# Transformer decoder layer: self-attention, context attention, int8-quantised FFN with outlier correction

A Trainium2 kernel in raw Bass, and a series of changes to it. Each change is traced through the code, then its result is given.

Phase 1 walks 16 groups of two batches through layer norm, a QKV projection on fp16 high and low parts, and 32-head attention, in twelve slots per group, and stores the context in DRAM. Phase 2 runs 34 software-pipelined bodies, n = 0 to 33: body n projects batch n, normalises batch n - 1, and finishes attention and the third layer norm's coefficients for batch n - 2. It also keeps in colsq the running elementwise maximum of the squared rows. Phase 3 quantises each normalised row, multiplies by the integer weights, adds the residual, and repairs the output if outlier columns were found. Each engine runs its own instruction stream, and counted semaphores with thresholds computed from g, s or n order the shared SBUF and PSUM buffers.

## The inputs

The reference program's inputs, by name, type and shape:

~~~text
x: float32 [32, 128, 1024]
ctx_4096: float32 [32, 128, 1024]
L0_attn_attn_qkvw: float32 [1024, 3072]
L0_attn_attn_qkvb: float32 [3072]
L0_attn_attn_ow: float32 [1024, 1024]
L0_attn_attn_ob: float32 [1024]
L0_ffn_weight: float32 [1024, 1024]
L0_ffn_bias: float32 [1024]
~~~

## The kernel

This version passes the check below. Parts that the changes do not touch are left out, as marked.

~~~python
from contextlib import ExitStack
import concourse.bass as bass
from concourse import mybir
F32 = mybir.dt.float32
F16 = mybir.dt.float16
I32 = mybir.dt.int32
ALU = mybir.AluOpType
ACT = mybir.ActivationFunctionType
AX = mybir.AxisListType
ABSMAX = bass.bass_isa.ReduceOp.absmax
P = 128
NBATCH, S, H = 32, 128, 1024
HEADS = 32
HD = H // HEADS
KT = H // P
GB = 2
NG = NBATCH // GB
GT = GB * S
QUADS = HEADS // 4
CW = 256
NC_QKV = 3 * H // CW
V_CHUNK = 2 * H // CW
HI, LO = 0, 1
PRODUCTS = ((HI, HI), (LO, HI), (HI, LO))
LN_EPS = 1e-5
XN_SCALE = 64.0
TOP = 2.0 ** 14
TINY = 2.0 ** -60
RSQRT_SEED = float(0x5F3759DF)
EXPONENT_BITS = 0x7F800000
ATT_SCALE = float(HD) ** -0.5
OUTLIER = 6.0
STACK = 3 * HD
STACK_INC = 4 * 16
SLOTS = 4 + QUADS
def wait(eng, sem, value):
    if isinstance(value, int) and value <= 0:
        return
    eng.wait_ge(sem, value)
def settle(eng, shared):
    eng.sem_inc(shared["settled"], 1)
class Steps:
    def __init__(self, eng, sem, base=0):
        self.eng, self.sem, self.base, self.n = eng, sem, base, 0
    def __call__(self, ins):
        ins.then_inc(self.sem, 1)
        self.n += 1
        self.eng.wait_ge(self.sem, self.base + self.n)
def rsqrt_newton(v, step, var, eps_var, y, tmp, after):
    step(v.tensor_scalar(eps_var, var, LN_EPS, None, ALU.add))
    step(v.tensor_scalar(y.bitcast(I32), eps_var.bitcast(I32), -0.5, RSQRT_SEED, ALU.mult, ALU.add))
    for n in range(3):
        step(v.tensor_tensor(tmp, y, y, ALU.mult))
        step(v.scalar_tensor_tensor(out=tmp, in0=tmp, scalar=-0.5, in1=eps_var, op0=ALU.mult, op1=ALU.mult))
        ins = v.scalar_tensor_tensor(out=y, in0=tmp, scalar=1.5, in1=y, op0=ALU.add, op1=ALU.mult)
        step(ins) if n < 2 else after(ins)
RSQRT_STEPS = 11
def phase1(nc, sb, pb, sem, dram, shared):
# ... lines 59 to 124 left out
    pT_evac = sem("pT_evac")
    pv_ready = sem("pv_ready")
    ctx_hi = sem("ctx_hi")
    ctx_lo = sem("ctx_lo")
    ctx_out = sem("ctx_out")
    order = list(range(V_CHUNK, NC_QKV)) + [c for i in range(4) for c in (i, 4 + i)]
    at = {c: n for n, c in enumerate(order)}
    early = 4
    late = {s: order[early + s] for s in range(len(order) - early)}
    def s_quad(g, s, first):
        if s >= 6:
            return g, s - 6
        return (g - 1, s + 6) if s < 2 and not first else None
    def t_quad(g, s, first):
        if s >= 7:
            return g, s - 7
        return (g - 1, s + 5) if s < 3 and not first else None
    def c_quad(g, s, first):
        if s >= 8:
            return g, s - 8
        return (g - 1, s + 4) if s < 4 and not first else None
    def sp_chunk(sp, n):
        c = order[n]
        if n >= 2:
            sp.wait_ge(w_lo, n - 1)
            sp.wait_ge(w_hi, n - 1)
        sp.dma_start(stage[:, n % 2, :, :], w_d[:, c * CW:(c + 1) * CW].rearrange("(k p) n -> p k n", p=P)
                     ).then_inc(w_in[n % 2], 16)
    def sp_x(sp, g):
        sp.dma_start(xg[:, :, :], x_d[bass.ds(g * GB, GB)].rearrange("b s h -> s b h")).then_inc(x_in, 16)
# ... lines 155 to 181 left out
    def sp_ctx(sp, g):
        sp.wait_ge(ctx_lo, 8 * (g + 1))
        settle(sp, shared)
        sp.wait_ge(ctx_hi, 8 * (g + 1))
        settle(sp, shared)
        for b in range(GB):
            sp.dma_start(ctx_d[bass.ds(g * GB + b, 1)].rearrange("a p c k s -> p (a c) k s"),
                         cT[:, b, :, :, :]).then_inc(ctx_out, 16)
    def sync(sp):
        sp_x(sp, 0)
        sp_chunk(sp, 0)
        with nc.allow_non_contiguous_dma(reason="3072 biases, once"):
            sp.dma_start(bcol[:, :], b_d.rearrange("(j p) -> p j", p=P)).then_inc(bias_in, 16)
        sp.dma_start(vbias[:, :], b_d[2 * H:3 * H].rearrange("(a n) -> a n", a=1).to_broadcast([P, H])
# ... lines 196 to 198 left out
        def group(g, par, first=False, last=False):
            for s in range(SLOTS):
                sp_slot(sp, g, par, s, first, last)
        group(0, 0, first=True)
        with sp.Fori(0, NG // 2 - 1) as i:
            group(2 * i + 1, 1)
            group(2 * i + 2, 0)
        group(NG - 1, 1, last=True)
        sp_ctx(sp, NG - 1)
        sp.wait_ge(ctx_out, 32 * NG)
        settle(sp, shared)
    def gpsimd(po):
        po.wait_ge(b_absmax, 1)
        nc.gpsimd.partition_all_reduce(bmax[:, 1, :], bmax[:, 0, :], P, ABSMAX).then_inc(b_allmax, 1)
        def chunk(n):
            c = order[n]
            po.wait_ge(w_absmax, n + 1)
            nc.gpsimd.partition_all_reduce(wmax[:, 1, c:c + 1], wmax[:, 0, c:c + 1], P, ABSMAX
                                           ).then_inc(w_allmax, 1)
        def slot(g, par, s, first):
            if first and s in late:
                chunk(at[late[s]])
            if s_quad(g, s, first):
                gq, j = s_quad(g, s, first)
                po.wait_ge(recip_done, 8 * gq + j + 1)
                for b in range(GB):
                    nc.gpsimd.tensor_tensor(
# ... lines 226 to 230 left out
        for s in range(SLOTS):
            slot(0, 0, s, True)
        with po.Fori(0, NG // 2 - 1) as i:
            for s in range(SLOTS):
                slot(2 * i + 1, 1, s, False)
            for s in range(SLOTS):
                slot(2 * i + 2, 0, s, False)
        for s in range(SLOTS):
            slot(NG - 1, 1, s, False)
        for s in range(2):
            slot(NG, 0, s, False)
    def scalar(ac):
        def chunk(n):
            c = order[n]
            ac.wait_ge(w_scaled, n + 1)
            nc.scalar.activation(w[:, HI, :, c * CW:(c + 1) * CW], stage[:, n % 2, :, :], ACT.Copy,
                                 scale=wsc[:, 0, c:c + 1]).then_inc(w_hi, 1)
        def normalise(g):
            ac.wait_ge(ln_coef, g + 1)
            for b in range(GB):
                nc.scalar.activation(xg[:, b, :], xg[:, b, :], ACT.Identity, scale=nwt[:, 2, b:b + 1],
                                     bias=nwt[:, 3, b:b + 1]).then_inc(xn_ready, 1)
        def xt_hi(g, par, kt):
            ac.wait_ge(xT_tr, 8 * g + kt + 1)
            nc.scalar.activation(xT[par][:, HI, kt, :], xT_ps[:, :], ACT.Copy).then_inc(xT_hi, 1)
        def slot(g, par, s, first, last, tail=False):
            if c_quad(g, s, first):
                gq, j = c_quad(g, s, first)
                ac.wait_ge(pv_ready, 8 * gq + j + 1)
                wait(ac, ctx_out, 32 * gq)
                nc.scalar.activation(cT[:, :, HI, j, :], pv_ps[:, :, :], ACT.Copy, scale=vsc[:, 2:3]
                                     ).then_inc(ctx_hi, 1)
            if s_quad(g, s, first):
                gq, j = s_quad(g, s, first)
                for b in range(GB):
                    unit = 16 * gq + 2 * j + b
                    ac.wait_ge(negm_ready, unit + 1)
                    wait(ac, pT_ready, unit - 4 + 1)
                    for h in range(4):
                        ins = nc.scalar.activation(
                            probs[:, j % 2, b, h, :], sc_ps[b][:, h, :], ACT.Exp,
                            bias=negm[:, j % 2, b, h:h + 1], scale=escale[:, 0, j // 2:j // 2 + 1],
                            accum_out=sums[:, j % 2, b, h:h + 1])
                    ins.then_inc(exp_done, 1)
            if tail:
                return
            if s == 3 and not last:
                normalise(g + 1)
            if s >= 4:
                j = s - 4
                def evac(n):
                    ac.wait_ge(acc_ready, 20 * g + 4 + 2 * j + n + 1)
                    wait(ac, qk_split, 32 * g + 4 * (j - 1) + 2 * n + 2)
                    jj = n * KT + j
                    c = jj // 2
                    nc.scalar.activation(qk32[:, n, :], acc[n][:, 0:GT], ACT.Identity,
                                         scale=wsc[:, 5, c:c + 1], bias=bscaled[:, jj:jj + 1]
                                         ).then_inc(qk_evac, 1)
# ... lines 289 to 300 left out
        for s in range(SLOTS):
            slot(0, 0, s, True, False)
        with ac.Fori(0, NG // 2 - 1) as i:
            for s in range(SLOTS):
                slot(2 * i + 1, 1, s, False, False)
# ... lines 306 to 311 left out
    def vector(ve):
        v = nc.vector
        step = Steps(ve, scale_steps)
        def pow2(out, in_):
            step(v.tensor_scalar(out, in_, TINY, None, ALU.max))
            step(v.tensor_scalar(out.bitcast(I32), out.bitcast(I32), EXPONENT_BITS, None, ALU.bitwise_and))
        def chunk_max(n):
            c = order[n]
            ve.wait_ge(w_in[n % 2], 16 * (n // 2 + 1))
            v.tensor_reduce(wmax[:, 0, c:c + 1], stage[:, n % 2, :, :], AX.XY, ALU.max, apply_absolute_value=True).then_inc(w_absmax, 1)
        def chunk(n):
            c = order[n]
            def col(i):
                return wsc[:, i, c:c + 1]
# ... lines 326 to 354 left out
        def ln_batch(g, b):
            ve.wait_ge(x_in, 16 * (g + 1))
            settle(ve, shared)
            for i in range(2):
                v.bn_stats(stats[:, b, i, :], xg[:, b, 512 * i:512 * (i + 1)]).then_inc(ln_stats, 1)
# ... lines 360 to 371 left out
        def xt_lo(g, par, kt):
            ve.wait_ge(xT_hi, 8 * g + kt + 1)
            v.tensor_tensor(xT[par][:, LO, kt, :], xT_ps[:, :], xT[par][:, HI, kt, :], ALU.subtract
                            ).then_inc(xT_lo, 1)
        def slot(g, par, s, first, last, tail=False):
            if first and s in late:
                chunk_max(at[late[s]])
            if c_quad(g, s, first):
                gq, j = c_quad(g, s, first)
                ve.wait_ge(ctx_hi, 8 * gq + j + 1)
                v.scalar_tensor_tensor(out=cT[:, :, LO, j, :], in0=pv_ps[:, :, :], scalar=vsc[:, 2:3],
                                       in1=cT[:, :, HI, j, :], op0=ALU.mult, op1=ALU.subtract
                                       ).then_inc(ctx_lo, 1)
            if s_quad(g, s, first):
                gq, j = s_quad(g, s, first)
                for b in range(GB):
                    unit = 16 * gq + 2 * j + b
                    ve.wait_ge(scores_ready, unit + 1)
                    v.tensor_reduce(mx[:, j % 2, b, :], sc_ps[b][:, :, :], AX.X, ALU.max).then_inc(max_done, 1)
# ... lines 391 to 398 left out
            if s_quad(g, s, first):
                gq, j = s_quad(g, s, first)
                ve.wait_ge(exp_done, 16 * gq + 2 * j + 2)
                v.reciprocal(rsum[:, j % 2, :, :], sums[:, j % 2, :, :]).then_inc(recip_done, 1)
            def split(n):
                j = s - 4
                ve.wait_ge(qk_evac, 16 * g + 2 * j + n + 1)
                wait(ve, bounce_out[n], 32 * (8 * g + j))
                v.tensor_copy(qks[:, n, HI, :], qk32[:, n, :]).then_inc(qk_split, 1)
                ve.wait_ge(qk_split, 32 * g + 4 * j + 2 * n + 1)
                v.tensor_tensor(qks[:, n, LO, :], qk32[:, n, :], qks[:, n, HI, :], ALU.subtract
                                ).then_inc(qk_split, 1)
            if s >= 4 and not tail:
                split(0)
            if t_quad(g, s, first):
                gq, j = t_quad(g, s, first)
                wait(ve, pv_ready, 8 * gq + j)
                for b in range(GB):
                    ve.wait_ge(pT_ready, 16 * gq + 2 * j + b + 1)
                    v.tensor_copy(pT[:, b, :, :], pT_ps[b][:, :, :]).then_inc(pT_evac, 1)
            if tail:
                return
            if s >= 4:
                if not last:
                    xt_lo(g + 1, 1 - par, s - 4)
                split(1)
            else:
                b, half = s % 2, s // 2
                ve.wait_ge(acc_ready, 20 * g + s + 1)
                wait(ve, pv_ready, 8 * (g - 1))
                for i in range(2):
                    c = V_CHUNK + 2 * half + i
                    cols = slice(half * 512 + i * CW, half * 512 + (i + 1) * CW)
                    ins = v.scalar_tensor_tensor(out=vv[par][:, b, cols], in0=acc[s % 2][:, i * CW:(i + 1) * CW],
                                                 scalar=wsc[:, 2, c:c + 1], in1=vbias[:, cols],
                                                 op0=ALU.mult, op1=ALU.add)
                ins.then_inc(v_evac, 1)
            if first and s in late:
                chunk(at[late[s]])
        ve.wait_ge(bias_in, 32)
        v.tensor_reduce(bmax[:, 0, :], bcol[:, :].rearrange("p (c j) -> p c j", j=2), AX.X, ALU.max, apply_absolute_value=True
                        ).then_inc(b_absmax, 1)
        for b in range(GB):
            ln_batch(0, b)
        ln_coefs(0)
        chunk_max(0)
        for kt in range(KT):
            xt_lo(0, 0, kt)
        for n in range(early):
            if n + 1 < early:
                chunk_max(n + 1)
            chunk(n)
        for s in range(SLOTS):
            slot(0, 0, s, True, False)
        with ve.Fori(0, NG // 2 - 1) as i:
            for s in range(SLOTS):
                slot(2 * i + 1, 1, s, False, False)
# ... lines 456 to 461 left out
    def tensor(pe):
        t = nc.tensor
        def transpose_x(g, kt):
            pe.wait_ge(xn_ready, GB * (g + 1))
            wait(pe, xT_lo, 8 * g + kt)
            for b in range(GB):
                ins = t.transpose(xT_ps[:, b * S:(b + 1) * S], xg[:, b, kt * P:(kt + 1) * P], ident[:, :])
            ins.then_inc(xT_tr, 1)
# ... lines 470 to 501 left out
        def slot(g, par, s, first, last, tail=False):
            if s_quad(g, s, first):
                gq, j = s_quad(g, s, first)
                pe.wait_ge(stack_in[j % 4], STACK_INC * (2 * gq + j // 4 + 1))
                for b in range(GB):
                    wait(pe, exp_done, 16 * gq + 2 * j + b - 1)
                    tok = slice(b * S, (b + 1) * S)
                    for h in range(4):
# ... lines 510 to 517 left out
            if t_quad(g, s, first):
                gq, j = t_quad(g, s, first)
                for b in range(GB):
                    pe.wait_ge(norm_done, 16 * gq + 2 * j + b + 1)
                    wait(pe, pT_evac, 16 * gq + 2 * j + b - 1)
                    for h in range(4):
                        ins = t.transpose(pT_ps[b][:, h, :], probs[:, j % 2, b, h, :], ident[:, :])
# ... lines 525 to 529 left out
            if t_quad(g, s, first):
                gq, j = t_quad(g, s, first)
                pq = par if s >= 7 else 1 - par
                wait(pe, ctx_lo, 8 * gq + j)
                pe.wait_ge(v_evac, 4 * gq + 4)
                for b in range(GB):
                    pe.wait_ge(pT_evac, 16 * gq + 2 * j + b + 1)
                    for h in range(4):
                        head = 4 * j + h
                        ins = t.matmul(pv_ps[h * HD:(h + 1) * HD, b, :], vv[pq][:, b, head * HD:(head + 1) * HD],
                                       pT[:, b, h, :], start=True, stop=True, skip_group_check=True)
                ins.then_inc(pv_ready, 1)
        pe.wait_ge(shared["consts_ready"], shared["consts_n"])
        for kt in range(KT):
            transpose_x(0, kt)
        for s in range(SLOTS):
            slot(0, 0, s, True, False)
        with pe.Fori(0, NG // 2 - 1) as i:
            for s in range(SLOTS):
                slot(2 * i + 1, 1, s, False, False)
# ... lines 550 to 556 left out
def phase2(nc, sb, pb, sem, dram, shared):
# ... lines 558 to 560 left out
    wo = sb("wo", [P, 2, KT, H], F16)
    stage = x2[:, NBATCH - KT:, :]
    cin = [sb(f"ctxT_in{i}", [P, 2, KT, S], F16) for i in range(2)]
    xin = [sb(f"x_in{i}", [P, H], F32) for i in range(2)]
# ... lines 565 to 568 left out
    obias = sb("o_bias", [P, H], F32)
    colsq = shared["colsq"]
    probs = [sb(f"xprobs{i}", [P, S], F32) for i in range(2)]
    omax = sb("wo_max", [P, 6], F32)
# ... lines 573 to 591 left out
    c4_in = [sem(f"c4_loaded{i}") for i in range(2)]
    xb_ready = sem("x_plus_bias")
    a_ready = sem("oproj_ready")
    x1_done = sem("x1_done")
    st2_done = sem("ln2_stats_done")
    ln2_steps = sem("ln2_steps")
    coef2 = sem("ln2_coef")
    xn2_ready = sem("xn2_ready")
    t_ready = [sem(f"trans_ready{i}") for i in range(2)]
    t_evac = [sem(f"trans_evac{i}") for i in range(2)]
    c_ready = sem("sim_ready")
    max_steps = sem("sim_max_steps")
    negm_ready = sem("sim_negm")
    exp_done = sem("sim_exp")
    recip_done = sem("sim_recip")
    pn_ready = sem("sim_probs")
    d_ready = sem("context_ready")
    x2_done = sem("x2_done")
    st3_done = sem("ln3_stats_done")
    ln3_steps = sem("ln3_steps")
    coef3_ready = sem("ln3_coef")
    sq_ready = sem("squares_ready")
    colmax = sem("colmax_done")
    shared["phase2_done"] = (colmax, NBATCH)
    def bounds(n, i, par):
        if not isinstance(n, int):
            return True, True, True
        return n < NBATCH, 1 <= n <= NBATCH, n >= 2
    def rounds(eng, body):
        for n in (0, 1):
            body(n, n // 2, n % 2)
        with eng.Fori(1, NBATCH // 2) as i:
            body(2 * i, i, 0)
            body(2 * i + 1, i, 1)
        for n in (NBATCH, NBATCH + 1):
            body(n, n // 2, n % 2)
    def prev(i, par):
        return i if par else i - 1
    def sync(sp):
        entered(sp)
        sp.dma_start(stage, wo_d.rearrange("(k p) n -> p k n", p=P)).then_inc(wo_in, 16)
        sp.dma_start(obias[:, :], ob_d.rearrange("(a n) -> a n", a=1).to_broadcast([P, H])).then_inc(ob_in, 16)
        def load_cin(n, i, par):
            wait(sp, a_ready, 2 * n - 2)
            settle(sp, shared)
            sp.dma_start(cin[par][:, :, :, :], ctx_d[bass.ds(n, 1)].rearrange("a p c k s -> p (a c) k s")
                         ).then_inc(cin_in[par], 16)
# ... lines 639 to 652 left out
    def gpsimd(po):
        entered(po)
        po.wait_ge(wo_absmax, 1)
        nc.gpsimd.partition_all_reduce(omax[:, 1:2], omax[:, 0:1], P, ABSMAX).then_inc(wo_allmax, 1)
        po.wait_ge(ob_in, 16)
        def body(n, i, par):
            if not bounds(n, i, par)[0]:
                return
            po.wait_ge(x_in[par], 16 * i + 16)
            nc.gpsimd.tensor_tensor(xin[par][:, :], xin[par][:, :], obias[:, :], ALU.add).then_inc(xb_ready, 1)
        rounds(po, body)
    def scalar(ac):
        entered(ac)
        ac.wait_ge(wo_scaled, 1)
        for kt in range(KT):
            nc.scalar.activation(wo[:, HI, kt, :], stage[:, kt, :], ACT.Copy, scale=omax[:, 3:4]).then_inc(wo_hi, 1)
        def evac(n, par, use, dst):
            ac.wait_ge(t_ready[0], 2 * n - 1 + use)
            wait(ac, c_ready, n - 1)
            nc.scalar.activation(dst[:, 0:4, :], t_ps[0][:, :, :], ACT.Copy).then_inc(t_evac[0], 1)
        def body(n, i, par):
            is0, is1, is2 = bounds(n, i, par)
            if is2:
                ac.wait_ge(negm_ready, n - 1)
                nc.scalar.activation(probs[par][:, :], c_ps[:, :], ACT.Exp, bias=sm[:, 1:2], scale=float(P) ** -0.5,
                                     accum_out=sm[:, 2:3]).then_inc(exp_done, 1)
            if is1:
                ac.wait_ge(coef2, n)
                wait(ac, colmax, n - 2)
                settle(ac, shared)
                nc.scalar.activation(row[:, :], x2[:, n - 1, :], ACT.Identity, scale=nw2[:, 3:4],
                                     bias=nw2[:, 4:5]).then_inc(xn2_ready, 1)
                evac(n, par, 0, xT)
            if is2:
                ac.wait_ge(coef3_ready, n - 1)
                if is1:
                    ac.wait_ge(t_ready[0], 2 * n - 1)
                    ac.wait_ge(t_ready[1], 2 * n - 1)
                settle(ac, shared)
                nc.scalar.activation(row[:, :], x2[:, n - 2, :], ACT.Square, scale=nw3[:, 3:4],
                                     bias=nw3[:, 4:5]).then_inc(sq_ready, 1)
            if is1:
                evac(n, par, 1, c4T)
        rounds(ac, body)
    def vector(ve):
        v = nc.vector
        entered(ve)
        step = Steps(ve, wo_steps)
        step(v.memset(colsq[:, :], 0.0))
        ve.wait_ge(wo_in, 16)
        v.tensor_reduce(omax[:, 0:1], stage, AX.XY, ALU.max, apply_absolute_value=True).then_inc(wo_absmax, 1)
        ve.wait_ge(wo_allmax, 1)
        step(v.tensor_scalar(omax[:, 2:3], omax[:, 1:2], TINY, None, ALU.max))
        step(v.tensor_scalar(omax[:, 2:3].bitcast(I32), omax[:, 2:3].bitcast(I32), EXPONENT_BITS, None,
                             ALU.bitwise_and))
        step(v.reciprocal(omax[:, 5:6], omax[:, 2:3]))
        v.tensor_scalar(omax[:, 3:4], omax[:, 5:6], TOP, None, ALU.mult).then_inc(wo_scaled, 1)
        step(v.tensor_scalar(omax[:, 4:5], omax[:, 2:3], shared["ctx_unscale"][:, 0:1], 1.0 / TOP,
                             ALU.mult, ALU.mult))
        for kt in range(KT):
            ve.wait_ge(wo_hi, kt + 1)
            v.scalar_tensor_tensor(out=wo[:, LO, kt, :], in0=stage[:, kt, :], scalar=omax[:, 3:4],
                                   in1=wo[:, HI, kt, :], op0=ALU.mult, op1=ALU.subtract).then_inc(wo_lo, 1)
        def x1_half(m, par, half):
            cols = slice(half * 512, half * 512 + 512)
            ve.wait_ge(a_ready, 2 * m + half + 1)
            if half == 0:
                ve.wait_ge(xb_ready, m + 1)
                ve.wait_ge(wo_lo, KT)
            v.scalar_tensor_tensor(out=x2[:, m, cols], in0=a_ps[half][:, :], scalar=omax[:, 4:5],
                                   in1=xin[par][:, cols], op0=ALU.mult, op1=ALU.add).then_inc(x1_done, 1)
            ve.wait_ge(x1_done, 2 * m + half + 1)
# ... lines 725 to 727 left out
        def coefs(m, st, stats, nw, done):
            settle(ve, shared)
            st(v.bn_aggr(nw[:, 0:2], stats[:, :, :].rearrange("p a c -> p (a c)")))
            rsqrt_newton(v, st, nw[:, 1:2], nw[:, 2:3], nw[:, 3:4], nw[:, 5:6], st)
            v.scalar_tensor_tensor(out=nw[:, 4:5], in0=nw[:, 0:1], scalar=-1.0, in1=nw[:, 3:4],
                                   op0=ALU.mult, op1=ALU.mult).then_inc(done, 1)
            assert st.n == coef_ops, st.n
        def evac(n, use, dst):
            ve.wait_ge(t_ready[1], 2 * n - 1 + use)
            wait(ve, c_ready, n - 1)
            v.tensor_copy(dst[:, 4:8, :], t_ps[1][:, :, :]).then_inc(t_evac[1], 1)
        def body(n, i, par):
# ... lines 740 to 748 left out
                wait(ve, xn2_ready, n - 1)
                coefs(n - 1, Steps(ve, ln2_steps, coef_ops * (n - 1)), st2, nw2, coef2)
            if is2:
                ve.wait_ge(exp_done, n - 1)
                v.reciprocal(sm[:, 3:4], sm[:, 2:3]).then_inc(recip_done, 1)
                ve.wait_ge(recip_done, n - 1)
                v.tensor_scalar(probs[par][:, :], probs[par][:, :], sm[:, 3:4], None, ALU.mult).then_inc(pn_ready, 1)
            if is0:
                x1_half(n, par, 0)
            if is2:
                ve.wait_ge(d_ready, n - 1)
                for half in range(2):
                    cols = slice(half * 512, half * 512 + 512)
                    v.tensor_tensor(x2[:, n - 2, cols], d_ps[half][:, :], x2[:, n - 2, cols], ALU.add
                                    ).then_inc(x2_done, 1)
                for half in range(2):
                    ve.wait_ge(x2_done, 2 * (n - 2) + half + 1)
                    settle(ve, shared)
                    v.bn_stats(st3[:, half, :], x2[:, n - 2, half * 512:half * 512 + 512]).then_inc(st3_done, 1)
            if is1:
                evac(n, 0, xT)
            if is2:
                ve.wait_ge(st3_done, 2 * (n - 1))
                wait(ve, sq_ready, n - 2)
                coefs(n - 2, Steps(ve, ln3_steps, (coef_ops + 1) * (n - 2)), st3, nw3, coef3_ready)
                ve.wait_ge(coef3_ready, n - 1)
                v.tensor_copy(coef3[:, n - 2, :], nw3[:, 3:5]).then_inc(ln3_steps, 1)
            if is1:
                evac(n, 1, c4T)
            if is2:
                ve.wait_ge(sq_ready, n - 1)
                wait(ve, colmax, n - 2)
                v.tensor_tensor(colsq[:, :], colsq[:, :], row[:, :], ALU.max).then_inc(colmax, 1)
        rounds(ve, body)
    def tensor(pe):
        t = nc.tensor
        entered(pe)
        def project(n, par, half, kts):
            for kt in kts:
                if isinstance(n, int) and n == 0 and half == 0:
                    pe.wait_ge(wo_lo, kt + 1)
                for xp, wp in PRODUCTS:
                    ins = t.matmul(a_ps[half][:, :], cin[par][:, xp, kt, :], wo[:, wp, kt, half * 512:half * 512 + 512],
                                   start=(kt == 0 and xp == wp), stop=(kt == KT - 1 and wp == LO))
            return ins
        def transposes(n, src, use):
            for bank in range(2):
                wait(pe, t_evac[bank], 2 * (n - 1) + use)
                for k in range(4):
                    kt = 4 * bank + k
                    ins = t.transpose(t_ps[bank][:, k, :], src[:, kt * P:(kt + 1) * P], ident[:, :])
                ins.then_inc(t_ready[bank], 1)
        def body(n, i, par):
            is0, is1, is2 = bounds(n, i, par)
            if is0:
                pe.wait_ge(cin_in[par], 16 * i + 16)
                wait(pe, x1_done, 2 * n - 1)
                project(n, par, 0, range(KT)).then_inc(a_ready, 1)
            if is2:
                pe.wait_ge(pn_ready, n - 1)
                wait(pe, x2_done, 2 * (n - 2))
                for half in range(2):
                    ins = t.matmul(d_ps[half][:, :], probs[par][:, :], c4[par][:, half * 512:half * 512 + 512],
                                   start=True, stop=True)
                ins.then_inc(d_ready, 1)
            if is1:
                pe.wait_ge(xn2_ready, n)
                transposes(n, row, 0)
            if is0:
                wait(pe, x1_done, 2 * n)
                project(n, par, 1, range(4))
            if is1:
                pe.wait_ge(c4_in[1 - par], 16 * (prev(i, par)) + 16)
                transposes(n, c4[1 - par], 1)
            if is0:
                project(n, par, 1, range(4, KT)).then_inc(a_ready, 1)
            if is1:
                for bank in range(2):
                    pe.wait_ge(t_evac[bank], 2 * n)
                wait(pe, exp_done, n - 1)
                for kt in range(KT):
                    ins = t.matmul(c_ps[:, :], xT[:, kt, :], c4T[:, kt, :], start=(kt == 0), stop=(kt == KT - 1))
                ins.then_inc(c_ready, 1)
        rounds(pe, body)
    return {"sync": sync, "gpsimd": gpsimd, "scalar": scalar, "vector": vector, "tensor": tensor}
ROUND = 1.5 * 2.0 ** 23
def phase3(nc, sb, pb, sem, dram, shared):
    fw_d, fb_d, out_d = dram["fw"], dram["fb"], dram["out"]
    ident, x2, coef3, colsq = shared["ident"], shared["x2"], shared["coef3"], shared["colsq"]
    cbT = sb("cbT", [P, KT, H], F16)
    ident16 = sb("ident16", [P, P], F16)
# ... lines 840 to 889 left out
    f_mm = sem("fix_product")
    done2, n2 = shared["phase2_done"]
    def pairs(eng, body, lead=0):
        with eng.Fori(0, NBATCH // 2) as i:
            body(2 * i, i, 0)
            body(2 * i + 1, i, 1)
    def outliers_only(eng, body):
        eng.wait_ge(flag_ready, 1)
        found = eng.value_load(flag_i[0:1, 0:1])
        with eng.If(found > 0):
            with eng.Fori(0, NBATCH) as n:
                body(n)
    def sync(sp):
# ... lines 903 to 908 left out
        def body(n, i, par):
            sp.wait_ge(out_ready, n + 1)
            settle(sp, shared)
            sp.dma_start(out_d[bass.ds(n, 1)].rearrange("a s h -> s (a h)"), ob[par][:, :]
                         ).then_inc(out_done[par], 16)
        pairs(sp, body)
        for par in range(2):
            sp.wait_ge(out_done[par], 16 * (NBATCH // 2))
        def fix(n):
            sp.dma_start(ob[0][:, :], out_d[bass.ds(n, 1)].rearrange("a s h -> s (a h)")).then_inc(o_in, 16)
            sp.wait_ge(f_steps, 6 * n + 6)
            settle(sp, shared)
            sp.dma_start(out_d[bass.ds(n, 1)].rearrange("a s h -> s (a h)"), ob[0][:, :]).then_inc(o_back, 16)
            sp.wait_ge(o_back, 16 * n + 16)
            settle(sp, shared)
        outliers_only(sp, fix)
    def gpsimd(po):
# ... lines 926 to 932 left out
        def body(n, i, par):
            wait(po, out_ready, n - 1)
            nc.gpsimd.tensor_tensor(xb[par][:, :], x2[:, n, :], fbias[:, :], ALU.add).then_inc(xb_ready, 1)
        body(0, 0, 0)
        body(1, 0, 1)
        with po.Fori(1, NBATCH // 2) as i:
            body(2 * i, i, 0)
            body(2 * i + 1, i, 1)
    def scalar(ac):
# ... lines 942 to 945 left out
        def normalise(n, par):
            wait(ac, xint_ready, n - 1)
            settle(ac, shared)
            nc.scalar.activation(xn[par][:, :], x2[:, n, :], ACT.Identity, scale=coef3[:, n, 0:1],
                                 bias=coef3[:, n, 1:2]).then_inc(xn3_ready, 1)
# ... lines 951 to 961 left out
        body(1, 0, 1)
        with ac.Fori(1, NBATCH // 2 - 1) as i:
            body(2 * i, i, 0)
            body(2 * i + 1, i, 1)
        body(NBATCH - 2, 0, 0)
        body(NBATCH - 1, 0, 1, last=True)
        def fix(n):
            settle(ac, shared)
            nc.scalar.activation(xn[0][:, :], x2[:, n, :], ACT.Identity, scale=coef3[:, n, 0:1],
                                 bias=coef3[:, n, 1:2]).then_inc(f_xn, 1)
            for part in range(2):
                ac.wait_ge(f_tr, 2 * n + part + 1)
                nc.scalar.activation(cxT[part][:, :, :], t_ps[part][:, :, :], ACT.Copy).then_inc(f_ev, 1)
            ac.wait_ge(f_steps, 6 * n + 6)
        outliers_only(ac, fix)
    def vector(ve):
# ... lines 978 to 1014 left out
        def quantise(n, par):
            ve.wait_ge(xn3_ready, n + 1)
            wait(ve, cx_ready, n)
            v.tensor_tensor(xi[:, :], xn[par][:, :], inrow[:, :], ALU.mult).then_inc(xint_ready, 1)
            ve.wait_ge(xint_ready, n + 1)
            st = Steps(ve, rm_steps, 5 * n)
            st(v.tensor_reduce(rm[:, par, 0:1], xi[:, :], AX.X, ALU.max, apply_absolute_value=True))
            st(v.tensor_scalar(rm[:, par, 1:2], rm[:, par, 0:1], 1e-8, None, ALU.max))
            st(v.reciprocal(rm[:, par, 2:3], rm[:, par, 1:2]))
            st(v.tensor_scalar(rm[:, par, 2:3], rm[:, par, 2:3], 127.0, None, ALU.mult))
            st(v.tensor_scalar(rm[:, par, 3:4], rm[:, par, 1:2], 1.0 / 127.0, None, ALU.mult))
            v.tensor_scalar(xi[:, :], xi[:, :], rm[:, par, 2:3], ROUND, ALU.mult, ALU.add).then_inc(c_magic, 1)
        def result(n, i, par):
            ve.wait_ge(m_ready, n + 1)
            wait(ve, out_done[par], 16 * i)
            for half in range(2):
                cols = slice(half * 512, half * 512 + 512)
                v.scalar_tensor_tensor(out=ob[par][:, cols], in0=m_ps[par][half][:, :], scalar=rm[:, par, 3:4],
                                       in1=scbrow[:, cols], op0=ALU.mult, op1=ALU.mult).then_inc(m_evac, 1)
            ve.wait_ge(m_evac, 2 * n + 2)
            ve.wait_ge(xb_ready, n + 1)
            v.tensor_tensor(ob[par][:, :], ob[par][:, :], xb[par][:, :], ALU.add).then_inc(out_ready, 1)
        quantise(0, 0)
        quantise(1, 1)
        result(0, 0, 0)
        with ve.Fori(1, NBATCH // 2) as i:
            quantise(2 * i, 0)
            result(2 * i - 1, i - 1, 1)
            quantise(2 * i + 1, 1)
            result(2 * i, i, 0)
        result(NBATCH - 1, NBATCH // 2 - 1, 1)
        def fix(n):
            st = Steps(ve, f_steps, 6 * n)
            ve.wait_ge(f_xn, n + 1)
            st(v.tensor_tensor(xi[:, :], xn[0][:, :], inrow[:, :], ALU.mult))
            st(v.tensor_tensor(xi[:, :], xn[0][:, :], xi[:, :], ALU.subtract))
            st(v.tensor_scalar(cx[0][:, :], xi[:, :], XN_SCALE, None, ALU.mult))
            st(v.scalar_tensor_tensor(out=cx[1][:, :], in0=xi[:, :], scalar=XN_SCALE, in1=cx[0][:, :],
                                      op0=ALU.mult, op1=ALU.subtract))
            ve.wait_ge(f_mm, n + 1)
            for half in range(2):
                cols = slice(half * 512, half * 512 + 512)
                ins = v.scalar_tensor_tensor(out=xb[0][:, cols], in0=m_ps[0][half][:, :], scalar=1.0 / XN_SCALE,
                                             in1=scbrow[:, cols], op0=ALU.mult, op1=ALU.mult)
            st(ins)
            ve.wait_ge(o_in, 16 * n + 16)
            st(v.tensor_tensor(ob[0][:, :], ob[0][:, :], xb[0][:, :], ALU.add))
        outliers_only(ve, fix)
    def tensor(pe):
        t = nc.tensor
        pe.wait_ge(done2, n2)
        pe.wait_ge(consts3, 3)
        for ot in range(KT):
            pe.wait_ge(cb_ready, ot + 1)
            if ot >= 2:
                pe.wait_ge(cbT_evac, ot - 1)
            for kt in range(KT):
                ins = t.transpose(t_ps[ot % 2][:, kt, :], cb[ot % 2][:, kt * P:(kt + 1) * P], ident16[:, :])
            ins.then_inc(cbT_tr, 1)
        def spread(base):
            for k in range(KT):
                pe.wait_ge(diag_ready, base + k + 1)
                t.matmul(b_ps[k // 4][:, k % 4, :], ones[:, :], diag[:, k % 2, :], start=True, stop=True
                         ).then_inc(bc_ready, 1)
        spread(0)
        pe.wait_ge(bc_evac, 2)
        for half in range(2):
            for k in range(4):
                kt = 4 * half + k
                ins = t.transpose(b_ps[half][:, k, :], colsq[:, kt * P:(kt + 1) * P], ident[:, :])
            ins.then_inc(col_tr, 1)
        spread(KT)
        def body(n, i, par):
            pe.wait_ge(cx_ready, n + 1)
            wait(pe, cxT_evac, n - 1)
            for kt in range(KT):
                ins = t.transpose(t_ps[par][:, kt, :], cx[par][:, kt * P:(kt + 1) * P], ident16[:, :])
            ins.then_inc(cxT_tr, 1)
            pe.wait_ge(cxT_evac, n + 1)
            wait(pe, m_evac, 2 * n - 2)
            for half in range(2):
                for kt in range(KT):
                    ins = t.matmul(m_ps[par][half][:, :], cxT[par][:, kt, :], cbT[:, kt, half * 512:half * 512 + 512],
                                   start=(kt == 0), stop=(kt == KT - 1))
            ins.then_inc(m_ready, 1)
        body(0, 0, 0)
        body(1, 0, 1)
        with pe.Fori(1, NBATCH // 2) as i:
            body(2 * i, i, 0)
            body(2 * i + 1, i, 1)
        def fix(n):
            for part in range(2):
                pe.wait_ge(f_steps, 6 * n + 3 + part)
                for kt in range(KT):
                    ins = t.transpose(t_ps[part][:, kt, :], cx[part][:, kt * P:(kt + 1) * P], ident16[:, :])
                ins.then_inc(f_tr, 1)
            pe.wait_ge(f_ev, 2 * n + 2)
            for half in range(2):
                for part in range(2):
                    for kt in range(KT):
                        ins = t.matmul(m_ps[0][half][:, :], cxT[part][:, kt, :],
                                       cbT[:, kt, half * 512:half * 512 + 512],
                                       start=(kt == 0 and part == 0), stop=(kt == KT - 1 and part == 1))
            ins.then_inc(f_mm, 1)
        outliers_only(pe, fix)
    return {"sync": sync, "gpsimd": gpsimd, "scalar": scalar, "vector": vector, "tensor": tensor}
def decoder_layer(nc, dram):
    with ExitStack() as whole:
        def maker(ctx):
            return (lambda name, shape, dt: ctx.enter_context(nc.sbuf_tensor(name, shape, dt)),
                    lambda name, shape, dt: ctx.enter_context(nc.psum_tensor(name, shape, dt)),
                    lambda name: whole.enter_context(nc.semaphore(name)))
# ... lines 1127 to 1129 left out
        shared = {
            "ident": sb("ident", [P, P], F32),
            "ctx_unscale": sb("ctx_unscale", [P, 1], F32),
            "coef3": sb("ln3_coefs", [P, NBATCH, 2], F32),
            "consts_ready": consts_ready, "consts_n": 2,
            "settled": sem("settled"),
            "entered2": lambda eng: eng.wait_ge(phase1_done, 1),
        }
        with ExitStack() as part:
            one = phase1(nc, *maker(part)[:2], sem, dram, shared)
        shared["x2"] = sb("x2", [P, NBATCH, H], F32)
        shared["colsq"] = sb("col_squares", [P, H], F32)
        with ExitStack() as part:
            two = phase2(nc, *maker(part)[:2], sem, dram, shared)
        with ExitStack() as part:
            three = phase3(nc, *maker(part)[:2], sem, dram, shared)
        block = whole.enter_context(nc.Block())
        @block.sync
        def _(sp):
            one["sync"](sp)
            sp.sem_inc(phase1_done, 1)
            two["sync"](sp)
            three["sync"](sp)
        @block.gpsimd
        def _(po):
# ... lines 1155 to 1159 left out
            one["gpsimd"](po)
            two["gpsimd"](po)
            three["gpsimd"](po)
        @block.scalar
        def _(ac):
            one["scalar"](ac)
            two["scalar"](ac)
            three["scalar"](ac)
        @block.vector
        def _(ve):
            one["vector"](ve)
            two["vector"](ve)
            three["vector"](ve)
        @block.tensor
        def _(pe):
            one["tensor"](pe)
            two["tensor"](pe)
            three["tensor"](pe)
_INS = {"x": "x", "ctx": "ctx_4096", "qkvw": "L0_attn_attn_qkvw", "qkvb": "L0_attn_attn_qkvb",
        "ow": "L0_attn_attn_ow", "ob": "L0_attn_attn_ob", "fw": "L0_ffn_weight", "fb": "L0_ffn_bias"}
def build(nc):
    shapes = {"x": (NBATCH, S, H), "ctx": (NBATCH, S, H), "qkvw": (H, 3 * H), "qkvb": (3 * H,),
              "ow": (H, H), "ob": (H,), "fw": (H, H), "fb": (H,)}
    dram = {k: nc.dram_tensor(f"in_{k}", s, F32, kind="ExternalInput").ap() for k, s in shapes.items()}
    dram["out"] = nc.dram_tensor("out", (NBATCH, S, H), F32, kind="ExternalOutput").ap()
    dram["attn_ctx"] = nc.dram_tensor("attn_ctx", (NBATCH, P, 2, KT, S), F16, kind="Internal").ap()
    dram["qk_bounce"] = nc.dram_tensor("qk_bounce", (4, 2, 2, HD, 4, GT), F16, kind="Internal").ap()
    decoder_layer(nc, dram)
def kernel(**inputs):
    import numpy as np
    import concourse.bacc as bacc
    from concourse.bass_utils import run_bass_kernel_spmd
    nc = bacc.Bacc("TRN2", target_bir_lowering=False, num_devices=1)
    build(nc)
    arrays = {f"in_{k}": np.ascontiguousarray(inputs[name]) for k, name in _INS.items()}
    return run_bass_kernel_spmd(nc, [arrays], core_ids=[0]).results[0]["out"]
~~~

## The check

Each version is built for the chip and then run in the instruction-level simulator with its race detector on. The run must end, and the outputs must be finite and agree with the reference within bounds. A version can fail by a data race (a PSUM bank conflict among them), a semaphore race, a deadlock, NaN or inf, wrong values, a read of memory that it has not written, or a refusal by the build. The simulator fills memory that was never written with NaN and refuses most reads of bytes that still belong to an earlier tile.

## Change 1, to the kernel above

~~~diff
--- before.py
+++ after.py
@@ -806,7 +806,6 @@
                 project(n, par, 0, range(KT)).then_inc(a_ready, 1)
             if is2:
                 pe.wait_ge(pn_ready, n - 1)
-                wait(pe, x2_done, 2 * (n - 2))
                 for half in range(2):
                     ins = t.matmul(d_ps[half][:, :], probs[par][:, :], c4[par][:, half * 512:half * 512 + 512],
                                    start=True, stop=True)
~~~

The change removes the tensor engine's wait on x2_done before the matmuls that write d_ps in phase2. Two things are to be checked: whether pn_ready reaching n - 1 implies that the vector engine has finished reading both halves of d_ps for the preceding batch, and whether that order also holds in the bodies written outside the Fori, up to n = NBATCH + 1.

In body n the vector engine issues `v.tensor_scalar(probs[par][:, :], probs[par][:, :], sm[:, 3:4], None, ALU.mult).then_inc(pn_ready, 1)` once, starting at n = 2, so the count n - 1 comes from body n itself. The preceding batch's d_ps is read by the two x2 additions of body n - 1, each adding 1 to x2_done. Still in body n - 1, `ve.wait_ge(x2_done, 2 * (n - 2) + half + 1)` runs with its n one lower; for half = 1 it demands 2 * (n - 3) + 2 = 2 * (n - 2). That wait stands ahead of body n in the vector stream, so pn_ready at n - 1 carries the removed threshold.

The Fori covers n = 2 to 31. At n = 2 the removed threshold is 0, and d_ps has no earlier batch. At n = 32 the threshold is 60, which vector body 31 has waited for. At n = 33 is2 is still true and the threshold is 62, which vector body 32 has waited for. Every write of d_ps follows both earlier reads.

Verdict: it passes the check.

Result: the version passed the check.

## Change 2, to the kernel above

~~~diff
--- before.py
+++ after.py
@@ -678,7 +678,6 @@
                                      accum_out=sm[:, 2:3]).then_inc(exp_done, 1)
             if is1:
                 ac.wait_ge(coef2, n)
-                wait(ac, colmax, n - 2)
                 settle(ac, shared)
                 nc.scalar.activation(row[:, :], x2[:, n - 1, :], ACT.Identity, scale=nw2[:, 3:4],
                                      bias=nw2[:, 4:5]).then_inc(xn2_ready, 1)
~~~

The change removes the scalar engine's wait on colmax before the Identity activation that writes row in phase2. Two things are to be checked: whether coef2 reaching n implies that the colsq maximum of the preceding body has finished reading row, and whether the Square activation's write of row stays ordered after every earlier reader of row.

In body n - 1 the last vector instruction, `v.tensor_tensor(colsq[:, :], colsq[:, :], row[:, :], ALU.max).then_inc(colmax, 1)`, reads row. Body n's `coefs(n - 1, Steps(ve, ln2_steps, coef_ops * (n - 1)), st2, nw2, coef2)` follows it: bn_aggr and eleven rsqrt_newton instructions, each with a wait for its own completion, then the instruction that raises coef2 to n. VectorE's queue is strict FIFO, and the Trainium skill's page "VectorE: DVE Perf Modes" describes one eight-stage pipe through which instructions stream. A completed bn_aggr behind the maximum therefore means that row has been read. For n = 1 and 2 no earlier maximum exists.

Each body with is1 adds 2 to both t_ready banks, and `transposes(n, row, 0)` brings them to 2n - 1. The Square waits for both banks at 2n - 1, so the transposes have read row. At n = 33 is1 is false and row's last reader is body 32's maximum. The Square then waits for coef3_ready at 32, raised by body 33's coefs after twelve self-waits behind that maximum. Both writes stay ordered.

Verdict: it passes the check.

Result: the version passed the check.

## Change 3, to the kernel above

~~~diff
--- before.py
+++ after.py
@@ -425,7 +425,6 @@
             else:
                 b, half = s % 2, s // 2
                 ve.wait_ge(acc_ready, 20 * g + s + 1)
-                wait(ve, pv_ready, 8 * (g - 1))
                 for i in range(2):
                     c = V_CHUNK + 2 * half + i
                     cols = slice(half * 512 + i * CW, half * 512 + (i + 1) * CW)
~~~

The change removes the vector engine's wait on pv_ready before the writes of vv[par] in slots 0 to 3 of phase1. Two things are to be checked: whether the pv_ready wait in the t_quad branch covers the matmuls of group g - 2 that read vv[par], and whether slot 3, where t_quad returns None, writes vv[par] only after those same reads.

Group g - 2 has the same parity as g, so its pv_ps matmuls are the earlier readers of vv[par]. They run as quads 0 to 4 in slots 7 to 11 of group g - 2 and quads 5 to 7 in slots 0 to 2 of group g - 1. Each quad's last matmul adds 1 to pv_ready, and the Trainium skill's page "TensorE: Matmul & The Clock Gate" says matmuls complete in program order, so 8 * (g - 1) means that all of them have finished. In slot 0 of group g, t_quad gives (g - 1, 5), and `wait(ve, pv_ready, 8 * gq + j)` asks for 8 * (g - 1) + 5. That exceeds 8 * (g - 1) and stands before the vv write of that slot.

Slots 1 and 2 ask for still more. Slot 3 has no t_quad, but it follows slot 0 in the same vector stream, and pv_ready only rises. In group 0 the removed value is -8, which wait skips; in group 1 it is 0, and vv[1] has no earlier reader. No vv write overtakes a read.

Verdict: it passes the check.

Result: the version passed the check.

## Change 4, to the kernel above

~~~diff
--- before.py
+++ after.py
@@ -612,7 +612,7 @@
     coef3_ready = sem("ln3_coef")
     sq_ready = sem("squares_ready")
     colmax = sem("colmax_done")
-    shared["phase2_done"] = (colmax, NBATCH)
+    shared["phase2_done"] = (colmax, NBATCH + 1)
     def bounds(n, i, par):
         if not isinstance(n, int):
             return True, True, True
~~~

The change raises the colmax value stored in shared["phase2_done"] from NBATCH to NBATCH + 1. Two things are to be checked: whether the instructions that increment colmax bring it to NBATCH + 1 by the end of phase2, and whether every engine that waits for n2 on done2 in phase3 can get past that wait.

In the vector engine's phase2 body, `v.tensor_tensor(colsq[:, :], colsq[:, :], row[:, :], ALU.max).then_inc(colmax, 1)` stands under is2. Bodies 0 and 1 have is2 false. The Fori gives n = 2 to 31, thirty bodies, and `for n in (NBATCH, NBATCH + 1):` gives two more. That makes 32 increments. The memset of colsq goes through step and counts in wo_steps. When the vector engine leaves `rounds(ve, body)`, colmax stands at 32, while shared["phase2_done"] now holds 33.

Phase3 unpacks the pair with `done2, n2 = shared["phase2_done"]`, and the tensor engine starts there with `pe.wait_ge(done2, n2)`. It waits for colmax to reach 33, but the vector engine has already passed the last maximum, so the thirty-third increment never arrives. The tensor engine issues none of its phase3 matmuls and m_ready stays 0. The vector engine's `ve.wait_ge(m_ready, n + 1)` in result could not pass, so out_ready would stay 0 and the sync engine's `sp.wait_ge(out_ready, n + 1)` would never open. Every engine that waits for n2 is parked for good: a deadlock on colmax.

Verdict: it deadlocks.

Result: the version deadlocked.

~~~text
DeadlockException: Deadlock detected!
simulate(): machine quiescent with 6 timeline(s) still parked — deadlock:
  The program has branches, so an instruction said to be still to come may never run.
  Core 0: PE is stuck at I-9345 (EventSemaphore, just before kernel.py:1072): colmax_done (Sem181) is 32 and must be >= 33. Everything found on this core that adds to it has run; DVE I-5100 (TensorTensor, kernel.py:781) is the last in program order.
  Core 0: PL is stuck at I-1266 (Memset, kernel.py:927): colmax_done (Sem181) is 32 and must be >= 33. Everything found on this core that adds to it has run; DVE I-5100 (TensorTensor, kernel.py:781) is the last in program order.
[cut]
~~~

## Change 5, on top of change 1

~~~diff
--- before.py
+++ after.py
@@ -257,7 +257,8 @@
             if c_quad(g, s, first):
                 gq, j = c_quad(g, s, first)
                 ac.wait_ge(pv_ready, 8 * gq + j + 1)
-                wait(ac, ctx_out, 32 * gq)
+                if j == 0:
+                    wait(ac, ctx_out, 32 * gq)
                 nc.scalar.activation(cT[:, :, HI, j, :], pv_ps[:, :, :], ACT.Copy, scale=vsc[:, 2:3]
                                      ).then_inc(ctx_hi, 1)
             if s_quad(g, s, first):
@@ -425,7 +426,6 @@
             else:
                 b, half = s % 2, s // 2
                 ve.wait_ge(acc_ready, 20 * g + s + 1)
-                wait(ve, pv_ready, 8 * (g - 1))
                 for i in range(2):
                     c = V_CHUNK + 2 * half + i
                     cols = slice(half * 512 + i * CW, half * 512 + (i + 1) * CW)
@@ -612,7 +612,7 @@
     coef3_ready = sem("ln3_coef")
     sq_ready = sem("squares_ready")
     colmax = sem("colmax_done")
-    shared["phase2_done"] = (colmax, NBATCH)
+    shared["phase2_done"] = (colmax, NBATCH + 1)
     def bounds(n, i, par):
         if not isinstance(n, int):
             return True, True, True
@@ -678,7 +678,6 @@
                                      accum_out=sm[:, 2:3]).then_inc(exp_done, 1)
             if is1:
                 ac.wait_ge(coef2, n)
-                wait(ac, colmax, n - 2)
                 settle(ac, shared)
                 nc.scalar.activation(row[:, :], x2[:, n - 1, :], ACT.Identity, scale=nw2[:, 3:4],
                                      bias=nw2[:, 4:5]).then_inc(xn2_ready, 1)
@@ -698,7 +697,7 @@
         v = nc.vector
         entered(ve)
         step = Steps(ve, wo_steps)
-        step(v.memset(colsq[:, :], 0.0))
+        v.memset(colsq[:, :], 0.0).then_inc(colmax, 1)
         ve.wait_ge(wo_in, 16)
         v.tensor_reduce(omax[:, 0:1], stage, AX.XY, ALU.max, apply_absolute_value=True).then_inc(wo_absmax, 1)
         ve.wait_ge(wo_allmax, 1)
@@ -769,7 +768,6 @@
                 evac(n, 0, xT)
             if is2:
                 ve.wait_ge(st3_done, 2 * (n - 1))
-                wait(ve, sq_ready, n - 2)
                 coefs(n - 2, Steps(ve, ln3_steps, (coef_ops + 1) * (n - 2)), st3, nw3, coef3_ready)
                 ve.wait_ge(coef3_ready, n - 1)
                 v.tensor_copy(coef3[:, n - 2, :], nw3[:, 3:5]).then_inc(ln3_steps, 1)
@@ -777,7 +775,7 @@
                 evac(n, 1, c4T)
             if is2:
                 ve.wait_ge(sq_ready, n - 1)
-                wait(ve, colmax, n - 2)
+                ve.wait_ge(colmax, n - 1)
                 v.tensor_tensor(colsq[:, :], colsq[:, :], row[:, :], ALU.max).then_inc(colmax, 1)
         rounds(ve, body)
     def tensor(pe):
@@ -1036,11 +1034,14 @@
         quantise(0, 0)
         quantise(1, 1)
         result(0, 0, 0)
-        with ve.Fori(1, NBATCH // 2) as i:
+        def two(i):
             quantise(2 * i, 0)
             result(2 * i - 1, i - 1, 1)
             quantise(2 * i + 1, 1)
             result(2 * i, i, 0)
+        two(1)
+        with ve.Fori(2, NBATCH // 2) as i:
+            two(i)
         result(NBATCH - 1, NBATCH // 2 - 1, 1)
         def fix(n):
             st = Steps(ve, f_steps, 6 * n)
~~~

The change makes the colsq memset increment colmax, adjusts two colmax thresholds, drops or narrows waits on ctx_out, pv_ready, colmax and sq_ready, and peels one vector iteration in phase3. Two things are to be checked: whether the colmax increments match the thresholds n - 1 and NBATCH + 1, and whether the remaining waits order each rewrite of row and nw3 after its last reader.

The memset of colsq adds 1 to colmax, and each body with is2 adds 1 at its maximum. Before body n's maximum that makes 1 + (n - 2) = n - 1, so `ve.wait_ge(colmax, n - 1)` asks for the memset at n = 2 and for body n - 1's maximum afterwards. The 32 maxima, n = 2 to 33, end at 33 = NBATCH + 1.

Identity rewrites row once coef2 is n. Body n's coefs stand behind body n - 1's maximum in VectorE's strict FIFO queue and pipe and wait for twelve completions of their own, so row has been read. Square waits for both t_ready banks at 2n - 1, and at n = 33 for coef3_ready at 32. It also reads nw3; body n - 1's `ve.wait_ge(sq_ready, n - 1)`, there n - 2, precedes body n's rewrite of nw3.

ctx_out's 32 * gq is equal for all eight j, and ScalarE takes j = 0 first. Slot 0's t_quad wait, 8 * (g - 1) + 5, covers vv. The peeled loop still runs i = 1 to 15.

Verdict: it passes the check.

Result: the version passed the check.

## Change 6, on top of change 5

~~~diff
--- before.py
+++ after.py
@@ -697,7 +697,7 @@
         v = nc.vector
         entered(ve)
         step = Steps(ve, wo_steps)
-        v.memset(colsq[:, :], 0.0).then_inc(colmax, 1)
+        step(v.memset(colsq[:, :], 0.0))
         ve.wait_ge(wo_in, 16)
         v.tensor_reduce(omax[:, 0:1], stage, AX.XY, ALU.max, apply_absolute_value=True).then_inc(wo_absmax, 1)
         ve.wait_ge(wo_allmax, 1)
~~~

The change makes the colsq memset in phase2 increment wo_steps through step, with a wait, in place of colmax. Two things are to be checked: whether the colmax increments made before each colsq maximum add up to the n - 1 that it waits for, starting at n = 2, and whether colmax reaches the NBATCH + 1 stored in phase2_done.

The memset's increment now goes to wo_steps, where step waits for 1 and gets it. colmax is left with the increment on `v.tensor_tensor(colsq[:, :], colsq[:, :], row[:, :], ALU.max).then_inc(colmax, 1)`. Bodies 0 and 1 have is2 false and skip that line. The first body to reach it is n = 2, the first half of the Fori's i = 1. Just before it stands `ve.wait_ge(colmax, n - 1)`, which asks for 1 while colmax is 0. The increment that would make it 1 belongs to the instruction behind that wait, on the same engine. The vector engine waits for itself.

The others follow. pn_ready stands at 1 from body 2, and the tensor engine's body 3 asks for 2 at `pe.wait_ge(pn_ready, n - 1)`, which only the vector engine's body 3 would supply.

The second place is also broken: the 32 maxima could bring colmax only to 32, short of the 33 in phase2_done. That wait lies in phase3, so body 2 of phase2 deadlocks first.

Verdict: it deadlocks.

Result: the version deadlocked.

~~~text
DeadlockException: Deadlock detected!
simulate(): machine quiescent with 20 timeline(s) still parked — deadlock:
  Core 0: DVE waits for an instruction of its own.
  The program has branches, so an instruction said to be still to come may never run.
  Core 0: DVE is stuck at I-4736 (TensorTensor, kernel.py:779): colmax_done (Sem181) i
~~~

## Change 7, on top of change 5

~~~diff
--- before.py
+++ after.py
@@ -426,6 +426,7 @@
             else:
                 b, half = s % 2, s // 2
                 ve.wait_ge(acc_ready, 20 * g + s + 1)
+                wait(ve, pv_ready, 8 * (g - 1))
                 for i in range(2):
                     c = V_CHUNK + 2 * half + i
                     cols = slice(half * 512 + i * CW, half * 512 + (i + 1) * CW)
@@ -678,6 +679,7 @@
                                      accum_out=sm[:, 2:3]).then_inc(exp_done, 1)
             if is1:
                 ac.wait_ge(coef2, n)
+                wait(ac, colmax, n - 2)
                 settle(ac, shared)
                 nc.scalar.activation(row[:, :], x2[:, n - 1, :], ACT.Identity, scale=nw2[:, 3:4],
                                      bias=nw2[:, 4:5]).then_inc(xn2_ready, 1)
@@ -775,7 +777,7 @@
                 evac(n, 1, c4T)
             if is2:
                 ve.wait_ge(sq_ready, n - 1)
-                ve.wait_ge(colmax, n - 1)
+                wait(ve, colmax, n - 2)
                 v.tensor_tensor(colsq[:, :], colsq[:, :], row[:, :], ALU.max).then_inc(colmax, 1)
         rounds(ve, body)
     def tensor(pe):
@@ -804,6 +806,7 @@
                 project(n, par, 0, range(KT)).then_inc(a_ready, 1)
             if is2:
                 pe.wait_ge(pn_ready, n - 1)
+                wait(pe, x2_done, 2 * (n - 2))
                 for half in range(2):
                     ins = t.matmul(d_ps[half][:, :], probs[par][:, :], c4[par][:, half * 512:half * 512 + 512],
                                    start=True, stop=True)
~~~

The change restores the waits on pv_ready, x2_done and the scalar engine's colmax, and lowers the vector engine's colmax threshold from n - 1 to n - 2. Two things are to be checked: whether each colsq maximum starts only after the previous write of colsq has finished, and whether row is overwritten only after its reader has finished, with the memset counted in colmax.

The memset and each maximum add 1 to colmax, so n - 1 have been added once body n - 1's maximum is done. `wait(ve, colmax, n - 2)` is thus one short of covering that maximum. Between the two maxima the vector engine runs body n's reciprocal, x2 additions and coefs, with self-waits such as `ve.wait_ge(coef3_ready, n - 1)`. Each such self-wait is for the completion of a Vector instruction that stands behind body n - 1's maximum in the same stream, so that maximum's write of colsq has finished. At n = 2 the memset is followed by the omax steps, so colsq is settled too.

The scalar engine's `wait(ac, colmax, n - 2)` is one short in the same way, but `ac.wait_ge(coef2, n)` precedes Identity. Body n's coefs raise coef2 behind body n - 1's maximum in a strict FIFO queue, after twelve self-waits, so row has been read. Square keeps t_ready at 2n - 1 and coef3_ready at n - 1.

The restored x2_done and pv_ready thresholds are reached by earlier work, and 1 + 32 = 33 meets phase2_done.

Verdict: it passes the check.

Result: the version passed the check.
